# Attention-input transpose moved from TensorE to a DMA transpose of 16-bit words, with a new merge step, renumbered semaphores and changed scheduling

A Trainium2 kernel in raw Bass, reviewed for correctness before it was run.

## The reference

~~~python
import numpy as np
import jax
import jax.numpy as jnp
def _softmax(x, axis=-1):
    return jax.nn.softmax(x, axis=axis)
def _gelu(x):
    return jax.nn.gelu(x, approximate=True)
def _silu(x):
    return jax.nn.silu(x)
def _sigmoid(x):
    return jax.nn.sigmoid(x)
def _layernorm(x, axis=-1, eps=1e-05):
    m = jnp.mean(x, axis=axis, keepdims=True)
    v = jnp.var(x, axis=axis, keepdims=True)
    return (x - m) / jnp.sqrt(v + eps)
def _scatter_add(tgt, idx, src, axis=0):
    return tgt.at[idx].add(src)
def _segment_sum(src, seg, n):
    return jax.ops.segment_sum(src, seg, n)
kernel_name = 'mk_macaron_d1_jaxref_r4_6b8d65'
def setup_inputs(seed: int=0):
    np.random.seed(seed)
    _w = jnp.asarray
    def _L0_attn_setup():
        import jax, jax.numpy as jnp
        import numpy as np
        EMBED = 256
        N_HEAD = 16
        HEAD_DIM = EMBED // N_HEAD
        key = jax.random.key(seed)
        ks = jax.random.split(key, 9)
        def xavier(k, shape, fan_in, fan_out):
            bound = float(np.sqrt(6.0 / (fan_in + fan_out)))
            return jax.random.uniform(k, shape, jnp.float32, -bound, bound)
        x = jax.random.normal(ks[0], (4, 512, EMBED), jnp.float32)
        wq = xavier(ks[1], (N_HEAD, EMBED, HEAD_DIM), EMBED, HEAD_DIM)
        wk = xavier(ks[2], (N_HEAD, EMBED, HEAD_DIM), EMBED, HEAD_DIM)
        wv = xavier(ks[3], (N_HEAD, EMBED, HEAD_DIM), EMBED, HEAD_DIM)
        bq = jnp.zeros((N_HEAD, 1, HEAD_DIM), jnp.float32)
        bk = jnp.zeros((N_HEAD, 1, HEAD_DIM), jnp.float32)
        bv = jnp.zeros((N_HEAD, 1, HEAD_DIM), jnp.float32)
        bnd = 1.0 / float(np.sqrt(EMBED))
        wo = jax.random.uniform(ks[4], (EMBED, EMBED), jnp.float32, -bnd, bnd)
        bo = jax.random.uniform(ks[5], (EMBED,), jnp.float32, -bnd, bnd)
        return {'x': x, 'wq': wq, 'bq': bq, 'wk': wk, 'bk': bk, 'wv': wv, 'bv': bv, 'wo': wo, 'bo': bo}
    _L0_attn_in = _L0_attn_setup()
    def _L0_ffn_setup():
        import jax, jax.numpy as jnp
        import numpy as np
        import math
        D_IN = 256
        FEATURES = (1024, 1024, 256)
        BATCH, SEQ = (8, 512)
        def _conn_dense(kernel_bool, x):
            w = jnp.where(kernel_bool, jnp.float32(1.0), jnp.float32(-1.0))
            return x @ w
        key = jax.random.key(seed)
        kx, kk0, kk1, kk2 = jax.random.split(key, 4)
        x = jax.random.normal(kx, (BATCH, SEQ, D_IN), dtype=jnp.float32)
        k0 = jax.random.randint(kk0, (2 * D_IN, FEATURES[0]), 0, 2).astype(jnp.bool_)
        k1 = jax.random.randint(kk1, (FEATURES[0], FEATURES[1]), 0, 2).astype(jnp.bool_)
        k2 = jax.random.randint(kk2, (FEATURES[1], FEATURES[2]), 0, 2).astype(jnp.bool_)
        s0 = jnp.asarray(1.0 / math.sqrt(2 * D_IN), dtype=jnp.float32)
        s1 = jnp.asarray(1.0 / math.sqrt(FEATURES[0]), dtype=jnp.float32)
        s2 = jnp.asarray(1.0 / math.sqrt(FEATURES[1]), dtype=jnp.float32)
        return {'x': x, 'k0': k0, 'k1': k1, 'k2': k2, 's0': s0, 's1': s1, 's2': s2}
    _L0_ffn_in = _L0_ffn_setup()
    _d = {'L0_attn_x': _L0_attn_in['x'], 'L0_attn_wq': _L0_attn_in['wq'], 'L0_attn_bq': _L0_attn_in['bq'], 'L0_attn_wk': _L0_attn_in['wk'], 'L0_attn_bk': _L0_attn_in['bk'], 'L0_attn_wv': _L0_attn_in['wv'], 'L0_attn_bv': _L0_attn_in['bv'], 'L0_attn_wo': _L0_attn_in['wo'], 'L0_attn_bo': _L0_attn_in['bo'], 'L0_ffn_k0': _L0_ffn_in['k0'], 'L0_ffn_k1': _L0_ffn_in['k1'], 'L0_ffn_k2': _L0_ffn_in['k2'], 'L0_ffn_s0': _L0_ffn_in['s0'], 'L0_ffn_s1': _L0_ffn_in['s1'], 'L0_ffn_s2': _L0_ffn_in['s2']}
    _x0 = _d['L0_attn_x']
    _d['L0_attn_x'] = jax.random.normal(jax.random.fold_in(jax.random.key(seed), 1), (2, 2048, 256), dtype=_x0.dtype)
    del _x0
    return _d
def reference(L0_attn_x, L0_attn_wq, L0_attn_bq, L0_attn_wk, L0_attn_bk, L0_attn_wv, L0_attn_bv, L0_attn_wo, L0_attn_bo, L0_ffn_k0, L0_ffn_k1, L0_ffn_k2, L0_ffn_s0, L0_ffn_s1, L0_ffn_s2):
    def _L0_attn_ref(x, wq, bq, wk, bk, wv, bv, wo, bo):
        import jax, jax.numpy as jnp
        import numpy as np
        EMBED = 256
        N_HEAD = 16
        HEAD_DIM = EMBED // N_HEAD
        q = jnp.einsum('bsd,hde->bhse', x, wq) + bq
        k = jnp.einsum('bsd,hde->bhse', x, wk) + bk
        v = jnp.einsum('bsd,hde->bhse', x, wv) + bv
        scale = 1.0 / jnp.sqrt(jnp.asarray(q.shape[-1], q.dtype))
        scores = jax.nn.softmax(jnp.einsum('bhse,bhte->bhst', q, k) * scale, axis=-1)
        att = jnp.einsum('bhst,bhte->bhse', scores, v)
        b, h, s, e = att.shape
        att = att.transpose(0, 2, 1, 3).reshape(b, s, h * e)
        return att @ wo.T + bo
    def _L0_ffn_ref(x, k0, k1, k2, s0, s1, s2):
        import jax, jax.numpy as jnp
        import numpy as np
        import math
        D_IN = 256
        FEATURES = (1024, 1024, 256)
        BATCH, SEQ = (8, 512)
        def _conn_dense(kernel_bool, x):
            w = jnp.where(kernel_bool, jnp.float32(1.0), jnp.float32(-1.0))
            return x @ w
        h = jnp.concatenate([x, -x], axis=-1)
        h = s0 * _conn_dense(k0, h)
        h = jax.nn.relu(h) * 2
        h = s1 * _conn_dense(k1, h)
        h = jax.nn.relu(h) * 2
        h = s2 * _conn_dense(k2, h)
        return h
    x = L0_attn_x
    x = x + 0.5 * _L0_ffn_ref(_layernorm(x, axis=-1), L0_ffn_k0, L0_ffn_k1, L0_ffn_k2, L0_ffn_s0, L0_ffn_s1, L0_ffn_s2)
    x = x + _L0_attn_ref(_layernorm(x, axis=-1), L0_attn_wq, L0_attn_bq, L0_attn_wk, L0_attn_bk, L0_attn_wv, L0_attn_bv, L0_attn_wo, L0_attn_bo)
    x = x + 0.5 * _L0_ffn_ref(_layernorm(x, axis=-1), L0_ffn_k0, L0_ffn_k1, L0_ffn_k2, L0_ffn_s0, L0_ffn_s1, L0_ffn_s2)
    return x
_drawn_inputs = setup_inputs
def setup_inputs(seed=0):
    import zlib
    import numpy as np
    out = dict(_drawn_inputs(seed))
    spreads = {'L0_attn_bq': (0.0, 0.8), 'L0_attn_bk': (0.0, 0.8), 'L0_attn_bv': (0.0, 0.1)}
    factors = {'L0_attn_bo': 2.754}
    for name, (base, spread) in spreads.items():
        noise = np.random.default_rng([zlib.crc32(name.encode()), seed]).standard_normal(out[name].shape)
        drawn = base * np.exp(spread * noise) if base else spread * noise
        out[name] = jnp.asarray(drawn.astype(out[name].dtype))
    for name, factor in factors.items():
        out[name] = (out[name] * factor).astype(out[name].dtype)
    return out
~~~

## The kernel before

This version passed the check below.

Parts that the change does not touch are left out, as marked.

~~~python
import math
from contextlib import ExitStack
from dataclasses import dataclass, replace
import concourse.bass as bass
from concourse import mybir
F32 = mybir.dt.float32
F16 = mybir.dt.float16
BF16 = mybir.dt.bfloat16
U8 = mybir.dt.uint8
I32 = mybir.dt.int32
ACT = mybir.ActivationFunctionType
ALU = mybir.AluOpType
AX = mybir.AxisListType
P = 128
BANK = 512
EPS = 1e-5
@dataclass
class Step:
    kind: str
    u: int = 0
    m: int = 0
    on_act: bool = True
# ... lines 23 to 28 left out
    dve: int = 0
    hi_dve: int = 0
    free_act: int = 0
    free_dve: int = 0
    mate: object = None
    def last(self):
        return self.hi == self.n
FILLS = {
    "turn_x": (4, 0.75, (1, 1), (0, 2)),
    "turn_at": (4, 0.75, (1, 0), (0, 1)),
    "l1": (4, 1, (1, 1), (0, 2)),
    "l2": (16, 1, (1, 1), (0, 2)),
    "l3": (32, 0.5, (0, 1), (0, 1)),
    "qk": (2, 4, (1, 1), (0, 2)),
    "gqk": (2, 4, (1, 0), (1, 0)),
    "sq": (1, 1, (0, 1), (0, 1)),
    "v": (4, 2, (0, 2), (0, 2)),
    "out": (4, 2, (0, 1), (0, 1)),
    "range": (1, 1, (0, 3), (0, 3)),
# ... lines 48 to 62 left out
def build(nc, x, wq, bq, wk, bk, wv, bv, wo_t, bo, k0, k1, k2, s0, s1, s2, out):
# ... lines 64 to 80 left out
    SAFE_SCORE = 60.0
    score_scale = float(hd) ** -0.5
    SAFE_NORMS = 0.98 * SAFE_SCORE * 2.0 / score_scale
    QK_SCALE = 1024.0
    RING = 4
    PROB_SLOTS = 8
    GROUP = 4
# ... lines 88 to 91 left out
    WHOLE = [0, 1, 2, 3, 5, 6, 7]
    SHARED = [5, 6, 7]
    O_BANK = 4
    def projections(u):
        return [Step("qk", u, n) for n in range(2 * kd)] + [Step("v", u, m) for m in range(2)]
    def squares(u, pair):
        return [Step("sq", u, 2 * pair), Step("sq", u, 2 * pair + 1)]
    def norm_turn(kind, u):
        steps = [Step("norm", u, kind), Step("xn", u, kind)]
        if kind != 1 and u:
            steps += [Step("split", u), Step("flip", u)]
        return steps
    def turns(kind, u):
        return [Step(kind, u, k) for k in range(kd)]
    def from_attention(u):
        return ([Step("fetch", u, half) for half in range(kd)],
                [Step("heads", u, c) for c in range(kd * tpb)], [Step("out", u, m) for m in range(2)])
    def layers(u, ahead, behind):
        steps, divide, project = [], [], []
        after = behind is not None and behind < blocks
# ... lines 112 to 116 left out
            if ahead >= blocks:
                fetch, divide, project = from_attention(ahead)
                steps += fetch
        early = after and behind % qblocks == qblocks - 1
        first = 4 if u < blocks else 2
        for m in range(kh):
            if m == 2 and ahead is not None and ahead < blocks:
                steps += norm_turn(0, ahead)
            if early and m == first:
                steps += turns("turn_at", behind)
            if early and m == first + 2:
                steps += projections(behind)
                if behind == qblocks - 1:
                    steps.append(Step("stage"))
            if project and m == kh - 2:
                steps += project + norm_turn(2, ahead)
            steps.append(Step("l2", u, m))
            if m in (1, 3):
                steps += divide[2 * m - 2:2 * m + 2]
        if after and not early:
            steps += turns("turn_at", behind)
        steps.append(Step("l3", u, 0))
        if after:
            if not early:
                steps += projections(behind)
            steps += squares(behind, 0)
        if behind == blocks:
            steps.append(Step("range", blocks - 1))
        steps.append(Step("l3", u, 1))
        if after:
# ... lines 147 to 157 left out
    find = {}
    def lay(s, ring, on_act):
        s.on_act = on_act
        if s.kind in FILLS:
            numbers.lay(s, ring)
        find[s.kind, s.u, s.m] = s
        work.append(s)
    while not (side[0].kind == "l2" and side[0].u == qblocks + 1):
        lay(side.pop(0), WHOLE, True)
    scores_free = max(numbers.held[b][0] for b in range(4)), max(numbers.held[b][1] for b in range(4))
    PAIRS = {"l1": (4, 4), "l2": (5, 3), "qk": (1, 1), "v": (2, 2), "out": (2, 2)}
    PART = 10.5
    LONG = {"norm": 1.0, "xn": 0.3, "split": 0.4, "flip": 0.0, "heads": 0.26, "peak": 0.3}
    waiting = []
    def lay_idle(n):
        while side and side[0].kind not in FILLS:
            s = side[0]
            if s.kind == "fetch" and n <= group_steps * (block_groups * (s.u - blocks) + 2 * (s.m + 1)):
                break
            side.pop(0)
            if s.kind in LONG:
                waiting.append(s)
            else:
                lay(s, SHARED, False)
    def lay_long(most):
        while waiting and LONG[waiting[0].kind] <= most:
            most -= LONG[waiting[0].kind]
            lay(waiting.pop(0), SHARED, False)
    def lay_pair(slots):
# ... lines 187 to 260 left out
        lay(side.pop(0), WHOLE, True)
    done_fast = (numbers.mm, numbers.act, numbers.dve)
    again_a, again_b = len(work), 0
    redo = 2 * blocks
    for i in range(blocks):
        if i + 1 < RING:
            lay(Step("load", redo + i), WHOLE, True)
    for i in range(blocks):
        u = redo + i
        for s in norm_turn(1, u) + turns("turn_at", u) + [Step("gqk", u, n) for n in range(2 * kd)] + [
                Step("v", u, 0), Step("v", u, 1)]:
            lay(s, WHOLE, True)
        lay(Step("load", u + RING - 1), WHOLE, True)
    again_b = len(work)
    done_inputs = (numbers.mm, numbers.act, numbers.dve)
    redo_out = redo + blocks
    for i in range(blocks):
        u = redo_out + i
        fetch, divide, project = from_attention(u)
# ... lines 280 to 282 left out
        if u + RING - 1 < redo_out + blocks:
            lay(Step("load", u + RING - 1), WHOLE, True)
    def block_of(u):
        return u % blocks
    changes_before, changes = {}, 0
    for s in work:
        if s.mate and s.last():
            changes_before[s.mm] = changes
            changes += 4 if s.kind in ("v", "out") else 2
    norm_no, place, read_before = {}, {}, {}
    readers = [0, find["l1", 0, kh - 1].mm]
    for s in work:
        if s.kind == "norm":
            norm_no[s.u, s.m] = len(norm_no)
            to = 0 if s.m == 1 or s.u == 0 else 1
            place[s.u, s.m], read_before[s.u, s.m] = to, readers[to]
            readers[to] = (find["l1", s.u, kh - 1] if to else find["turn_at" if s.m else "turn_x", s.u, kd - 1]).mm
    flip_no = {u: no for no, u in enumerate(s.u for s in work if s.kind == "flip")}
    stores, last_norm = {}, {}
    for s in work:
        if s.kind == "l3":
            stores[s.u] = 1
        if s.kind == "norm":
            last_norm[s.u] = norm_no[s.u, s.m]
    def stores_until(u):
        return 32 * sum(stores.get(v, 0) for v in range(u % RING, u + 1, RING))
    with ExitStack() as ctx:
        def sb(name, shape, dt):
            return ctx.enter_context(nc.sbuf_tensor(name, shape, dt))
        def sem(name):
            return ctx.enter_context(nc.semaphore(name))
        pe, dve, act, pool, sp = nc.tensor, nc.vector, nc.scalar, nc.gpsimd, nc.sync
        psum = ctx.enter_context(nc.psum_tensor("psum", [P, 8, BANK], F32))
# ... lines 316 to 348 left out
        root = sb("root", [P, 6, tpb], F32)
        root_i = sb("root_i", [P, 2, tpb], I32)
        rstd = sb("rstd", [P, 2, tpb], F32)
        norms = sb("norms", [P, 2, kd, blocks], F32)
        peak = sb("peak", [P, 2, kd], F32)
        flag_f = sb("flag_f", [P, 4], F32)
        flag = sb("flag", [1, 1], I32)
        table = sb("table", [1, 2], F32)
        xt = xn[:, 1].rearrange("p t d -> p (t d)").bitcast(F16).rearrange("p (h k t) -> p h k t", h=2, k=kd)
        raw_words = prob[:, :, :, :].rearrange("p s h c -> p (s h c)")
        n0, n1, n2 = 2 * kd * hidden // 4, kh * hidden // 4, kh * dim // 4
        assert n0 + n1 + n2 <= PROB_SLOTS * 2 * BANK
        k0_raw = raw_words[:, 0:n0].bitcast(U8).rearrange("p (k n) -> p k n", k=2 * kd)
        k1_raw = raw_words[:, n0:n0 + n1].bitcast(U8).rearrange("p (k n) -> p k n", k=kh)
        k2_raw = raw_words[:, n0 + n1:n0 + n1 + n2].bitcast(U8).rearrange("p (k n) -> p k n", k=kh)
        def internal(name, shape, dt):
            return nc.dram_tensor(name, shape, dt, kind="Internal").ap()
        x1_dram = internal("x1_rows", (tokens, dim), F32)
        q_dram = internal("q_halves", (dim, 2, 2, tokens), F16)
# ... lines 368 to 377 left out
        piece_out = [sem(f"piece_out{n}") for n in range(2 * kd)]
        staged = [sem(f"staged{n}") for n in range(2)]
        o_out = [sem(f"o_out{n}") for n in range(2)]
        att_in = [sem(f"att_in{n}") for n in range(kd)]
        consts, scal_done, table_seed, table_ready = (
            sem(n) for n in ("consts", "scal_done", "table_seed", "table_ready"))
        w0_done, w1_act, w1_dve, w2_done, qk_scaled = (
            sem(n) for n in ("w0_done", "w1_act", "w1_dve", "w2_done", "qk_scaled"))
        mm_done, act_done, dve_done = sem("mm_done"), sem("act_done"), sem("dve_done")
        ln, ln_x, split, flipped, squared, peaked, bo_added, halves = (
            sem(n) for n in ("ln", "ln_x", "split", "flipped", "squared", "peaked", "bo_added", "halves"))
        qk_sem, exp_sem, pv_sem = sem("qk"), sem("exp"), sem("pv")
        o_copied, den_inv, att_ready = sem("o_copied"), sem("den_inv"), sem("att_ready")
        g_zero, g_in, g_pe, g_max, g_mout, g_mrow, g_exp, g_pv, g_o = (
            sem(n) for n in ("g_zero", "g_in", "g_pe", "g_max", "g_mout", "g_mrow", "g_exp", "g_pv", "g_o"))
        g_out = [sem(f"g_out{n}") for n in range(2)]
        CONSTS = 6
        IDENT = 3
        SCALARS = 10
        WEIGHTS_IN = 16 * 10
        LN_STEPS = 2 * tpb + 14
        STAGE = 16 * 2 * 2
        O_MOVE = 16 * 2 * GROUP
        O_ZEROED = 1
# ... lines 402 to 407 left out
        def wait_hi(engine, s):
            if s.on_act:
                engine.wait_ge(act_done, s.act)
            else:
                engine.wait_ge(dve_done, s.hi_dve)
# ... lines 413 to 459 left out
        def pool_scalars():
# ... lines 461 to 463 left out
            pool.wait_ge(scal_done, 2)
            pool.tensor_tensor(scal[:, 6:9], scal[:, 6:9], scal[:, 3:6], ALU.subtract).then_inc(scal_done, 1)
            pool.wait_ge(scal_done, 3)
            w1_factor = ACT1_SCALE / ACT0_SCALE
# ... lines 468 to 509 left out
                    pe_fill(s)
        def pe_fill(s):
            u, m, bank = s.u, s.m, s.bank
            if s.lo == 0:
                if s.free_act:
                    pe.wait_ge(act_done, s.free_act)
                if s.free_dve:
                    pe.wait_ge(dve_done, s.free_dve)
            for j in range(s.lo, s.hi):
                if s.kind in ("turn_x", "turn_at"):
                    n = norm_no[u, 1 if s.kind == "turn_at" else 0 if u < blocks else 2]
                    if j == 0 and m == 0:
                        pe.wait_ge(ln_x, tpb * (n + 1))
                        pe.wait_ge(consts, IDENT)
                    mm = pe.transpose(psum[:, bank, j * P:(j + 1) * P], xn[:, 0, j, m * P:(m + 1) * P], ident[:])
                elif s.kind == "l1":
                    half, k = divmod(j, kd)
                    if u and m == 0 and j == 0:
                        pe.wait_ge(flipped, 16 * (flip_no[u] + 1))
                    if u == 0 and m == 0 and half == 0:
                        wait_hi(pe, find["turn_x", u, k])
                        pe.wait_ge(w0_done, k + 1)
                    if u == 0 and m == kh // 2 and j < kd:
                        pe.wait_ge(w0_done, kd + k + 1)
                    if u == 0 and m == 0 and half == 1:
                        pe.wait_ge(dve_done, find["turn_x", u, k].dve)
                    mm = pe.matmul(psum[:, bank, :], w0[:, k, m * P:(m + 1) * P], xt[:, half, k, :],
                                   start=(j == 0), stop=(j == s.n - 1))
                elif s.kind == "l2":
                    half, k = divmod(j, kh)
                    if m == 0 and half == 0:
                        wait_hi(pe, find["l1", u, k])
                        if u == 0 and k % 2 == 0:
                            pe.wait_ge(w1_act, k // 2 + 1)
                        if u == 0 and k % 2 == 1:
                            pe.wait_ge(w1_dve, k // 2 + 1)
                    if m == 0 and half == 1:
                        pe.wait_ge(dve_done, find["l1", u, k].dve)
                    mm = pe.matmul(psum[:, bank, :], w1[:, k, m * P:(m + 1) * P], (h0_hi, h0_lo)[half][:, k, :],
                                   start=(j == 0), stop=(j == s.n - 1))
                elif s.kind == "l3":
                    t, jj = divmod(j, 2 * kh)
                    half, k = divmod(jj, kh)
                    if m == 0 and t == 0 and half == 0:
                        wait_hi(pe, find["l2", u, k])
                        if u == 0:
                            pe.wait_ge(w2_done, 1)
                    if m == 0 and t == 0 and half == 1:
                        pe.wait_ge(dve_done, find["l2", u, k].dve)
                    tile = m * per_bank + t
                    mm = pe.matmul(psum[:, bank, t * dim:(t + 1) * dim], (h1_hi, h1_lo)[half][:, k, tile * P:(tile + 1) * P],
                                   w2[:, k, :], start=(jj == 0), stop=(jj == 2 * kh - 1))
                elif s.kind in ("qk", "gqk"):
                    if m == 0:
                        turn = find["turn_at", u, j]
                        if turn.on_act:
                            pe.wait_ge(act_done, turn.act)
                        else:
                            pe.wait_ge(dve_done, turn.dve)
                        pe.wait_ge(qk_scaled, 4)
                    w, half = (wq_sb, wk_sb)[m % 2], m // 2
                    mm = pe.matmul(psum[:, bank, :], w[:, j, half * P:(half + 1) * P], at[:, j, :],
                                   start=(j == 0), stop=(j == kd - 1))
                elif s.kind == "sq":
                    pe.wait_ge(squared, 2 * kd * u + m + 1)
                    pe.wait_ge(consts, CONSTS)
                    mm = pe.matmul(psum[:, bank, :], head_ones[:], square[:, m % 2, :], start=True, stop=True)
                elif s.kind in ("v", "out"):
# ... lines 578 to 584 left out
                elif s.kind == "range":
                    pe.wait_ge(peaked, 3)
                    mm = pe.transpose(psum[0:1, bank, 0:P], flag_f[:, kd:kd + 1], ident[:])
            if s.last():
                mm.then_inc(mm_done, 1)
        def out_no(u):
            return u - blocks if u < redo else u - redo_out + blocks
        def ready_after(u, m):
            return 2 * tpb * out_no(u) + tpb + per_bank * (m + 1)
        def pe_pair(s):
            u, n = s.u, s.mate.n
            if s.lo == 0:
                for bank in (s, s.mate):
                    if bank.free_act:
                        pe.wait_ge(act_done, bank.free_act)
                    if bank.free_dve:
                        pe.wait_ge(dve_done, bank.free_dve)
            wide = s.kind in ("v", "out")
            length = kd if wide else n
            for i in range(s.lo, s.hi):
                part, turned = (i // (2 * length), i // length % 2) if wide else (0, i // length)
                j = i % length
                if turned and j == 0:
                    pe.wait_ge(halves, changes_before[s.mm] + 2 * (part + 1))
                term, k = (0, j) if wide or s.kind == "qk" else divmod(j, n // 2)
                if not turned:
                    if s.kind == "l1" and s.m == 0 and i == 0:
                        pe.wait_ge(flipped, 16 * (flip_no[u] + 1))
                    elif s.kind == "l2" and s.m == 0:
                        before = find["l1", u, k]
                        if term == 0:
                            wait_hi(pe, before)
                        else:
                            pe.wait_ge(dve_done, before.dve)
                    elif s.kind == "qk" and s.m == 0:
                        pe.wait_ge(dve_done, find["turn_at", u, k].dve)
                        pe.wait_ge(qk_scaled, 4)
                    elif s.kind == "out" and i == 0:
                        pe.wait_ge(att_ready, ready_after(u, 1))
                for bank, first in ((s, 0), (s.mate, 1)):
                    r, m = (first + turned + part) % 2, bank.m
                    rows, cols = slice(64 * r, 64 * r + 64), slice(m * P, (m + 1) * P)
                    to = psum[:, bank.bank, :]
                    if s.kind == "l1":
                        w, a = w0[rows, k, cols], xt[rows, term, k, :]
# ... lines 630 to 639 left out
                    if i == 2 * n - 1:
                        mm.then_inc(mm_done, 1)
                    elif not turned and j == length - 1:
                        mm.then_inc(halves, 1)
        def pe_scores(n, tile, pair):
            g, tp = divmod(n, group_steps)
# ... lines 646 to 655 left out
        def pe_values(n):
            g, tp = divmod(n, group_steps)
            b, g4 = g // (qblocks * block_groups), g % block_groups
            for tile in range(2):
                t = 2 * tp + tile
                if t == 0:
                    pe.wait_ge(o_copied, O_ZEROED + g)
                    pe.wait_ge(dve_done, find["v", (b + 1) * qblocks - 1, 1].dve)
                for j in range(GROUP):
                    e = 4 * n + 2 * tile + j // 2
# ... lines 666 to 670 left out
        def pe_attention(n):
            if n == 0:
                pe.wait_ge(act_done, scores_free[0])
                pe.wait_ge(dve_done, scores_free[1])
            if n % group_steps == 0:
                g = n // group_steps
                pe.wait_ge(staged[g % 2], STAGE * (g // 2 + 1))
        def act_steps(steps):
            for s in steps:
                u, m, bank = s.u, s.m, s.bank
                if s.kind == "att":
                    act_attention(s.u)
                elif s.kind == "w1":
                    act_w1()
                elif not s.on_act or s.kind not in FILLS or not s.last():
                    continue
                elif s.kind == "turn_x":
                    act.wait_ge(mm_done, s.mm)
                    act.activation(xt[:, 0, m, :], psum[:, bank, :], ACT.Copy).then_inc(act_done, 1)
                elif s.kind == "turn_at":
                    act.wait_ge(mm_done, s.mm)
                    act.activation(at[:, m, :], psum[:, bank, :], ACT.Copy).then_inc(act_done, 1)
                elif s.kind in ("l1", "l2"):
                    hi = (h0_hi if s.kind == "l1" else h1_hi)[:, m, :]
                    act.wait_ge(mm_done, s.mm)
                    act.activation(hi, psum[:, bank, :], ACT.Relu).then_inc(act_done, 1)
                elif s.kind == "qk":
                    act.wait_ge(qk_scaled, 4)
                    act.wait_ge(mm_done, s.mm)
                    if u:
                        act.wait_ge(piece_out[m], pieces_out(m, u))
                    bias = (bq_sb, bk_sb)[m % 2][:, m // 2:m // 2 + 1]
                    act.activation(piece[:, m, 0, :], psum[:, bank, :], ACT.Identity, bias=bias).then_inc(act_done, 1)
                elif s.kind == "gqk":
                    act.wait_ge(mm_done, s.mm)
                    if u > redo:
                        act.wait_ge(piece_out[m], pieces_out(m, blocks) + 16 * (u - redo))
                    else:
                        act.wait_ge(piece_out[m], pieces_out(m, blocks))
                    bias = (bq_sb, bk_sb)[m % 2][:, m // 2:m // 2 + 1]
                    act.activation(g_piece(m), psum[:, bank, :], ACT.Identity, bias=bias).then_inc(act_done, 1)
        def act_attention(n):
            for tile in range(2):
# ... lines 714 to 720 left out
        def dve_steps(steps):
            for s in steps:
                u, m, bank = s.u, s.m, s.bank
                if s.kind == "o":
                    dve_o(s.u)
                elif s.kind == "norm":
                    dve_norm(s)
                elif s.kind == "xn":
                    dve_xn(s)
                elif s.kind == "split":
                    dve_split(s)
                elif s.kind == "heads":
                    dve_heads(s)
                elif s.kind == "peak":
                    dve_peak()
                elif s.kind == "w0":
                    dve_w0(m)
                elif s.kind == "w1":
                    dve_w1()
                elif s.kind not in FILLS or not s.last():
                    continue
                elif s.kind == "turn_x":
                    if s.on_act:
                        dve.wait_ge(act_done, s.act)
                    else:
                        dve.wait_ge(mm_done, s.mm)
                        dve.tensor_copy(xt[:, 0, m, :], psum[:, bank, :]).then_inc(dve_done, 1)
                        dve.wait_ge(dve_done, s.hi_dve)
                    dve.tensor_tensor(xt[:, 1, m, :], psum[:, bank, :], xt[:, 0, m, :], ALU.subtract).then_inc(dve_done, 1)
                elif s.kind == "turn_at":
                    if not s.on_act:
                        dve.wait_ge(mm_done, s.mm)
                        dve.tensor_copy(at[:, m, :], psum[:, bank, :]).then_inc(dve_done, 1)
                elif s.kind in ("l1", "l2"):
                    hi, lo = (h0_hi, h0_lo) if s.kind == "l1" else (h1_hi, h1_lo)
                    if s.on_act:
                        dve.wait_ge(act_done, s.act)
                    else:
                        dve.wait_ge(mm_done, s.mm)
                        dve.tensor_scalar(hi[:, m, :], psum[:, bank, :], 0.0, None, ALU.max).then_inc(dve_done, 1)
                        dve.wait_ge(dve_done, s.hi_dve)
                    dve.scalar_tensor_tensor(lo[:, m, :], psum[:, bank, :], 0.0, hi[:, m, :], ALU.max, ALU.subtract
                                             ).then_inc(dve_done, 1)
                elif s.kind == "l3":
                    xs = x_sb[:, u % RING, m * per_bank:(m + 1) * per_bank, :].rearrange("p a b -> p (a b)")
                    dve.wait_ge(mm_done, s.mm)
                    dve.scalar_tensor_tensor(xs, psum[:, bank, :], out_factor, xs, ALU.mult, ALU.add).then_inc(dve_done, 1)
                elif s.kind == "qk":
                    bias = (bq_sb, bk_sb)[m % 2][:, m // 2:m // 2 + 1]
                    dve.wait_ge(qk_scaled, 4)
                    if s.on_act:
                        dve.wait_ge(act_done, s.act)
                    else:
                        dve.wait_ge(mm_done, s.mm)
                        dve.wait_ge(piece_out[m], pieces_out(m, u))
                        dve.tensor_scalar(piece[:, m, 0, :], psum[:, bank, :], bias, None, ALU.add).then_inc(dve_done, 1)
                        dve.wait_ge(dve_done, s.hi_dve)
                    dve.scalar_tensor_tensor(piece[:, m, 1, :], psum[:, bank, :], bias, piece[:, m, 0, :],
                                             ALU.add, ALU.subtract).then_inc(dve_done, 1)
                elif s.kind == "sq":
                    dve.wait_ge(mm_done, s.mm)
                    dve.reduce_max(norms[:, m % 2, m // 2, u:u + 1], psum[:, bank, :], AX.X).then_inc(dve_done, 1)
                elif s.kind == "v":
                    dve.wait_ge(mm_done, s.mm)
                    for t in range(per_bank):
                        dve.tensor_tensor(v_sb[:, block_of(u) * tpb + m * per_bank + t, :, 0:hd],
                                          psum[:, bank, t * dim:(t + 1) * dim].rearrange("p (h e) -> p h e", e=hd),
                                          bv_sb[:].rearrange("p (h e) -> p h e", e=hd), ALU.add).then_inc(dve_done, 1)
                elif s.kind == "out":
                    xs = x_sb[:, u % RING, m * per_bank:(m + 1) * per_bank, :].rearrange("p a b -> p (a b)")
                    dve.wait_ge(bo_added, out_no(u) + 1)
                    dve.wait_ge(mm_done, s.mm)
                    dve.tensor_tensor(xs, psum[:, bank, :], xs, ALU.add).then_inc(dve_done, 1)
                elif s.kind == "range":
                    dve_range(s)
        def dve_norm(s):
            u, n = s.u, norm_no[s.u, s.m]
            m, base = moment[:, n % 2], LN_STEPS * n
            if s.m == 2:
                dve.wait_ge(dve_done, find["out", u, 1].dve)
            elif s.m == 1 and u < blocks:
                dve.wait_ge(dve_done, find["l3", u, 1].dve)
            elif u:
                dve.wait_ge(x_in[u % RING], 16 * x_loads(u))
            for t in range(tpb):
                if u == 0:
                    dve.wait_ge(x0_in[t], 16)
                dve.bn_stats(stats[:, t, :], x_sb[:, u % RING, t, :]).then_inc(ln, 1)
            dve.wait_ge(ln, base + tpb)
            for t in range(tpb):
                dve.bn_aggr(m[:, t, :], stats[:, t, :]).then_inc(ln, 1)
            dve.wait_ge(ln, base + 2 * tpb)
            var, minus_half, square_y, factor = (root[:, k, :] for k in range(4))
            dve.tensor_scalar(var, m[:, :, 1], EPS, None, ALU.add).then_inc(ln, 1)
            dve.wait_ge(ln, base + 2 * tpb + 1)
            dve.tensor_scalar(root_i[:, 0, :], var.bitcast(I32), 1, None, ALU.logical_shift_right).then_inc(ln, 1)
            dve.tensor_scalar(minus_half, var, -0.5, None, ALU.mult).then_inc(ln, 1)
            dve.wait_ge(ln, base + 2 * tpb + 3)
            dve.tensor_scalar(root_i[:, 1, :], root_i[:, 0, :], -1.0, float(0x5f3759df), ALU.mult, ALU.add).then_inc(ln, 1)
            y = root_i[:, 1, :].bitcast(F32)
            for k in range(3):
                at_k = base + 2 * tpb + 4 + 3 * k
                dve.wait_ge(ln, at_k)
                dve.tensor_tensor(square_y, y, y, ALU.mult).then_inc(ln, 1)
                if k == 2 and n == 0:
                    dve.wait_ge(scal_done, SCALARS)
                if k == 2:
                    dve.tensor_scalar(root[:, 5, :], y, 1.0 if s.m == 1 else scal[:, 12:13], None, ALU.mult
                                      ).then_inc(ln, 1)
                    y, at_k = root[:, 5, :], at_k + 1
                dve.wait_ge(ln, at_k + 1)
                dve.tensor_tensor(factor, square_y, minus_half, ALU.mult).then_inc(ln, 1)
                dve.wait_ge(ln, at_k + 2)
                to = rstd[:, n % 2, :] if k == 2 else root[:, 4, :] if k == 0 else root_i[:, 0, :].bitcast(F32)
                dve.scalar_tensor_tensor(to, factor, 1.5, y, ALU.add, ALU.mult).then_inc(ln, 1)
                y = to
        def dve_xn(s):
            u, n = s.u, norm_no[s.u, s.m]
            dve.wait_ge(ln, LN_STEPS * (n + 1))
            if read_before[u, s.m]:
                dve.wait_ge(mm_done, read_before[u, s.m])
            for t in range(tpb):
                dve.tensor_scalar(xn[:, place[u, s.m], t, :], x_sb[:, u % RING, t, :], moment[:, n % 2, t, 0:1],
                                  rstd[:, n % 2, t:t + 1], ALU.subtract, ALU.mult).then_inc(ln_x, 1)
        def dve_split(s):
            rows = xn[:, 1].rearrange("p t (k d) -> p k t d", k=kd)
            dve.wait_ge(ln_x, tpb * (norm_no[s.u, 0 if s.u < blocks else 2] + 1))
            dve.tensor_copy(xs[:, 0], rows).then_inc(split, 1)
            dve.wait_ge(split, 2 * flip_no[s.u] + 1)
            dve.tensor_tensor(xs[:, 1], rows, xs[:, 0], ALU.subtract).then_inc(split, 1)
        def dve_heads(s):
            half, c = divmod(s.m, tpb)
            no = out_no(s.u)
            cols = slice(c * P, (c + 1) * P)
            dve.wait_ge(att_in[half], 16 * 2 * (no + 1))
            dve.reciprocal(den_t[:, half, cols], den_t[:, half, cols]).then_inc(den_inv, 1)
            dve.wait_ge(den_inv, 2 * tpb * no + s.m + 1)
            dve.tensor_tensor(att_t[:, half, cols], att_t[:, half, cols], den_t[:, half, cols], ALU.mult
                              ).then_inc(att_ready, 1)
# ... lines 860 to 864 left out
        def dve_peak():
            dve.wait_ge(dve_done, find["sq", blocks - 1, 2 * kd - 1].dve)
            dve.tensor_reduce(peak[:], norms[:], AX.X, ALU.max).then_inc(peaked, 1)
            dve.wait_ge(peaked, 1)
            dve.tensor_tensor(flag_f[:, 0:kd], peak[:, 0, :], peak[:, 1, :], ALU.add).then_inc(peaked, 1)
            dve.wait_ge(peaked, 2)
            dve.reduce_max(flag_f[:, kd:kd + 1], flag_f[:, 0:kd], AX.X).then_inc(peaked, 1)
        def dve_range(s):
            dve.wait_ge(mm_done, s.mm)
            dve.reduce_max(flag_f[0:1, 0:1], psum[0:1, s.bank, 0:P], AX.X).then_inc(dve_done, 1)
            dve.wait_ge(dve_done, s.dve - 2)
# ... lines 876 to 879 left out
        def pool_steps(steps):
            for s in steps:
                u, m = s.u, s.m
                if s.kind == "qk" and s.last():
                    wait_hi(pool, s)
                    if 2 * kd * u + m >= 2:
                        v, k = (u, m - 2) if m >= 2 else (u - 1, m + 2)
                        pool.wait_ge(mm_done, find["sq", v, k].mm)
                    pool.tensor_tensor(square[:, m % 2, :], piece[:, m, 0, :], piece[:, m, 0, :], ALU.mult
                                       ).then_inc(squared, 1)
                elif s.kind == "fetch" and m == 0:
                    pool.wait_ge(x_in[u % RING], 16 * x_loads(u))
                    pool.tensor_tensor(x_sb[:, u % RING], x_sb[:, u % RING],
                                       bo_sb[:].unsqueeze(1).broadcast_to((P, tpb, dim)), ALU.add).then_inc(bo_added, 1)
        def sp_steps(steps):
            for s in steps:
# ... lines 896 to 899 left out
                        if g + 1 < groups:
                            sp_stage(g + 1)
                elif s.kind == "o":
                    sp_o(u)
                elif s.kind == "stage":
                    sp_stage(u)
                elif s.kind == "load":
                    sp_load(u)
                elif s.kind == "flip":
                    sp.wait_ge(split, 2 * (flip_no[u] + 1))
                    sp.dma_start(xt.rearrange("p h k (t r) -> p (h k t) r", r=P), xs[:].rearrange("p h k t d -> p (h k t d)"),
                                 transpose=True).then_inc(flipped, 16)
                elif s.kind == "fetch":
                    sp_fetch(u, m)
                elif s.kind not in FILLS or not s.last():
                    continue
                elif s.kind == "qk":
                    sp.wait_ge(dve_done, s.dve)
                    dims, columns = slice(m // 2 * P, (m // 2 + 1) * P), slice(u * BANK, (u + 1) * BANK)
                    if m % 2:
# ... lines 920 to 923 left out
                elif s.kind == "gqk":
                    i = block_of(u)
                    sp.wait_ge(act_done, s.act)
                    sp.dma_start(gqk_dram[m % 2, m // 2 * P:(m // 2 + 1) * P, i * BANK:(i + 1) * BANK], g_piece(m)
                                 ).then_inc(piece_out[m], 16)
# ... lines 929 to 933 left out
        def sp_load(u):
            old = u - RING
            if old >= 0:
                if stores_until(old):
                    sp.wait_ge(x_out[old % RING], stores_until(old))
                sp.wait_ge(ln_x, tpb * (last_norm[old] + 1))
            if u >= blocks:
                i = block_of(u)
# ... lines 942 to 970 left out
        def sp_fetch(u, half):
# ... lines 972 to 976 left out
            else:
                for n in range(2):
                    sp.wait_ge(g_out[n], 16 * heads * qblocks * batches)
            if no:
                before = find["out", u - 1 if u != redo_out else redo - 1, 1]
# ... lines 982 to 995 left out
        G_IN = 16 * 2
        G_PE = key_tiles + 1 + key_tiles * qblocks
        G_MAX = key_tiles + 1
# ... lines 999 to 1140 left out
def kernel(**inputs):
# ... lines 1142 to 1158 left out
    args = [nc.dram_tensor(n, v.shape, mybir.dt.from_np(v.dtype), kind="ExternalInput").ap()
            for n, v in arrays.items()]
    shape = a["attn_x"].shape
    result = nc.dram_tensor("out_y", shape, F32, kind="ExternalOutput").ap()
# ... lines 1163 to 1166 left out
~~~

## The change

The normalised rows that feed the q, k and v projections were transposed on TensorE through PSUM and copied to `at`. The change takes that work off TensorE and the PSUM banks. VectorE splits each fp32 row into its two 16-bit words in `xs`, the existing DMA transpose turns both halves back into `xn[:, 0]`, and a new `merge` step interleaves the words into `at`. Splits and flips of all kinds share one numbering, so `xs` and the `flipped` semaphore serve both users in turn.

~~~diff
--- before.py
+++ after.py
@@ -6,8 +6,9 @@
 F32 = mybir.dt.float32
 F16 = mybir.dt.float16
 BF16 = mybir.dt.bfloat16
 U8 = mybir.dt.uint8
+U16 = mybir.dt.uint16
 I32 = mybir.dt.int32
 ACT = mybir.ActivationFunctionType
 ALU = mybir.AluOpType
 AX = mybir.AxisListType
@@ -34,9 +35,8 @@
     def last(self):
         return self.hi == self.n
 FILLS = {
     "turn_x": (4, 0.75, (1, 1), (0, 2)),
-    "turn_at": (4, 0.75, (1, 0), (0, 1)),
     "l1": (4, 1, (1, 1), (0, 2)),
     "l2": (16, 1, (1, 1), (0, 2)),
     "l3": (32, 0.5, (0, 1), (0, 1)),
     "qk": (2, 4, (1, 1), (0, 2)),
@@ -97,10 +97,10 @@
     def squares(u, pair):
         return [Step("sq", u, 2 * pair), Step("sq", u, 2 * pair + 1)]
     def norm_turn(kind, u):
         steps = [Step("norm", u, kind), Step("xn", u, kind)]
-        if kind != 1 and u:
-            steps += [Step("split", u), Step("flip", u)]
+        if kind == 1 or u:
+            steps += [Step("split", u, kind), Step("flip", u, kind)]
         return steps
     def turns(kind, u):
         return [Step(kind, u, k) for k in range(kd)]
     def from_attention(u):
@@ -122,9 +122,9 @@
         for m in range(kh):
             if m == 2 and ahead is not None and ahead < blocks:
                 steps += norm_turn(0, ahead)
             if early and m == first:
-                steps += turns("turn_at", behind)
+                steps.append(Step("merge", behind))
             if early and m == first + 2:
                 steps += projections(behind)
                 if behind == qblocks - 1:
                     steps.append(Step("stage"))
@@ -133,9 +133,9 @@
             steps.append(Step("l2", u, m))
             if m in (1, 3):
                 steps += divide[2 * m - 2:2 * m + 2]
         if after and not early:
-            steps += turns("turn_at", behind)
+            steps.append(Step("merge", behind))
         steps.append(Step("l3", u, 0))
         if after:
             if not early:
                 steps += projections(behind)
@@ -166,9 +166,9 @@
         lay(side.pop(0), WHOLE, True)
     scores_free = max(numbers.held[b][0] for b in range(4)), max(numbers.held[b][1] for b in range(4))
     PAIRS = {"l1": (4, 4), "l2": (5, 3), "qk": (1, 1), "v": (2, 2), "out": (2, 2)}
     PART = 10.5
-    LONG = {"norm": 1.0, "xn": 0.3, "split": 0.4, "flip": 0.0, "heads": 0.26, "peak": 0.3}
+    LONG = {"norm": 1.0, "xn": 0.3, "split": 0.4, "flip": 1.0, "merge": 0.4, "heads": 0.26, "peak": 0.3}
     waiting = []
     def lay_idle(n):
         while side and side[0].kind not in FILLS:
             s = side[0]
@@ -266,9 +266,9 @@
         if i + 1 < RING:
             lay(Step("load", redo + i), WHOLE, True)
     for i in range(blocks):
         u = redo + i
-        for s in norm_turn(1, u) + turns("turn_at", u) + [Step("gqk", u, n) for n in range(2 * kd)] + [
+        for s in norm_turn(1, u) + [Step("merge", u)] + [Step("gqk", u, n) for n in range(2 * kd)] + [
                 Step("v", u, 0), Step("v", u, 1)]:
             lay(s, WHOLE, True)
         lay(Step("load", u + RING - 1), WHOLE, True)
     again_b = len(work)
@@ -288,17 +288,17 @@
     for s in work:
         if s.mate and s.last():
             changes_before[s.mm] = changes
             changes += 4 if s.kind in ("v", "out") else 2
-    norm_no, place, read_before = {}, {}, {}
-    readers = [0, find["l1", 0, kh - 1].mm]
+    norm_no, place, read_before, last_read = {}, {}, {}, find["l1", 0, kh - 1].mm
     for s in work:
         if s.kind == "norm":
             norm_no[s.u, s.m] = len(norm_no)
-            to = 0 if s.m == 1 or s.u == 0 else 1
-            place[s.u, s.m], read_before[s.u, s.m] = to, readers[to]
-            readers[to] = (find["l1", s.u, kh - 1] if to else find["turn_at" if s.m else "turn_x", s.u, kd - 1]).mm
-    flip_no = {u: no for no, u in enumerate(s.u for s in work if s.kind == "flip")}
+            place[s.u, s.m] = 0 if s.m == 1 or s.u == 0 else 1
+            if place[s.u, s.m]:
+                read_before[s.u], last_read = last_read, find["l1", s.u, kh - 1].mm
+    flip_no = {(s.u, s.m): no for no, s in enumerate(s for s in work if s.kind == "flip")}
+    merge_no = {u: no for no, u in enumerate(s.u for s in work if s.kind == "merge")}
     stores, last_norm = {}, {}
     for s in work:
         if s.kind == "l3":
             stores[s.u] = 1
@@ -354,8 +354,11 @@
         flag_f = sb("flag_f", [P, 4], F32)
         flag = sb("flag", [1, 1], I32)
         table = sb("table", [1, 2], F32)
         xt = xn[:, 1].rearrange("p t d -> p (t d)").bitcast(F16).rearrange("p (h k t) -> p h k t", h=2, k=kd)
+        row_words = xn[:, 0].rearrange("p t d -> p (t d)").bitcast(U16).rearrange("p (t k d w) -> p w k t d", k=kd, d=P, w=2)
+        turned = xn[:, 0].rearrange("p t d -> p (t d)").bitcast(U16).rearrange("p (w k t) -> p w k t", w=2, k=kd)
+        at_words = at[:].rearrange("p k t -> p (k t)").bitcast(U16).rearrange("p (k t w) -> p w k t", k=kd, w=2)
         raw_words = prob[:, :, :, :].rearrange("p s h c -> p (s h c)")
         n0, n1, n2 = 2 * kd * hidden // 4, kh * hidden // 4, kh * dim // 4
         assert n0 + n1 + n2 <= PROB_SLOTS * 2 * BANK
         k0_raw = raw_words[:, 0:n0].bitcast(U8).rearrange("p (k n) -> p k n", k=2 * kd)
@@ -383,10 +386,10 @@
             sem(n) for n in ("consts", "scal_done", "table_seed", "table_ready"))
         w0_done, w1_act, w1_dve, w2_done, qk_scaled = (
             sem(n) for n in ("w0_done", "w1_act", "w1_dve", "w2_done", "qk_scaled"))
         mm_done, act_done, dve_done = sem("mm_done"), sem("act_done"), sem("dve_done")
-        ln, ln_x, split, flipped, squared, peaked, bo_added, halves = (
-            sem(n) for n in ("ln", "ln_x", "split", "flipped", "squared", "peaked", "bo_added", "halves"))
+        ln, ln_x, split, flipped, merged, squared, peaked, bo_added, halves = (
+            sem(n) for n in ("ln", "ln_x", "split", "flipped", "merged", "squared", "peaked", "bo_added", "halves"))
         qk_sem, exp_sem, pv_sem = sem("qk"), sem("exp"), sem("pv")
         o_copied, den_inv, att_ready = sem("o_copied"), sem("den_inv"), sem("att_ready")
         g_zero, g_in, g_pe, g_max, g_mout, g_mrow, g_exp, g_pv, g_o = (
             sem(n) for n in ("g_zero", "g_in", "g_pe", "g_max", "g_mout", "g_mrow", "g_exp", "g_pv", "g_o"))
@@ -515,18 +518,17 @@
                     pe.wait_ge(act_done, s.free_act)
                 if s.free_dve:
                     pe.wait_ge(dve_done, s.free_dve)
             for j in range(s.lo, s.hi):
-                if s.kind in ("turn_x", "turn_at"):
-                    n = norm_no[u, 1 if s.kind == "turn_at" else 0 if u < blocks else 2]
+                if s.kind == "turn_x":
                     if j == 0 and m == 0:
-                        pe.wait_ge(ln_x, tpb * (n + 1))
+                        pe.wait_ge(ln_x, tpb)
                         pe.wait_ge(consts, IDENT)
                     mm = pe.transpose(psum[:, bank, j * P:(j + 1) * P], xn[:, 0, j, m * P:(m + 1) * P], ident[:])
                 elif s.kind == "l1":
                     half, k = divmod(j, kd)
                     if u and m == 0 and j == 0:
-                        pe.wait_ge(flipped, 16 * (flip_no[u] + 1))
+                        pe.wait_ge(flipped, 16 * (flip_no[u, 0 if u < blocks else 2] + 1))
                     if u == 0 and m == 0 and half == 0:
                         wait_hi(pe, find["turn_x", u, k])
                         pe.wait_ge(w0_done, k + 1)
                     if u == 0 and m == kh // 2 and j < kd:
@@ -559,14 +561,10 @@
                     tile = m * per_bank + t
                     mm = pe.matmul(psum[:, bank, t * dim:(t + 1) * dim], (h1_hi, h1_lo)[half][:, k, tile * P:(tile + 1) * P],
                                    w2[:, k, :], start=(jj == 0), stop=(jj == 2 * kh - 1))
                 elif s.kind in ("qk", "gqk"):
-                    if m == 0:
-                        turn = find["turn_at", u, j]
-                        if turn.on_act:
-                            pe.wait_ge(act_done, turn.act)
-                        else:
-                            pe.wait_ge(dve_done, turn.dve)
+                    if m == 0 and j == 0:
+                        pe.wait_ge(merged, 2 * (merge_no[u] + 1))
                         pe.wait_ge(qk_scaled, 4)
                     w, half = (wq_sb, wk_sb)[m % 2], m // 2
                     mm = pe.matmul(psum[:, bank, :], w[:, j, half * P:(half + 1) * P], at[:, j, :],
                                    start=(j == 0), stop=(j == kd - 1))
@@ -608,17 +606,17 @@
                     pe.wait_ge(halves, changes_before[s.mm] + 2 * (part + 1))
                 term, k = (0, j) if wide or s.kind == "qk" else divmod(j, n // 2)
                 if not turned:
                     if s.kind == "l1" and s.m == 0 and i == 0:
-                        pe.wait_ge(flipped, 16 * (flip_no[u] + 1))
+                        pe.wait_ge(flipped, 16 * (flip_no[u, 0 if u < blocks else 2] + 1))
                     elif s.kind == "l2" and s.m == 0:
                         before = find["l1", u, k]
                         if term == 0:
                             wait_hi(pe, before)
                         else:
                             pe.wait_ge(dve_done, before.dve)
-                    elif s.kind == "qk" and s.m == 0:
-                        pe.wait_ge(dve_done, find["turn_at", u, k].dve)
+                    elif s.kind == "qk" and s.m == 0 and i == 0:
+                        pe.wait_ge(merged, 2 * (merge_no[u] + 1))
                         pe.wait_ge(qk_scaled, 4)
                     elif s.kind == "out" and i == 0:
                         pe.wait_ge(att_ready, ready_after(u, 1))
                 for bank, first in ((s, 0), (s.mate, 1)):
@@ -686,11 +684,8 @@
                     continue
                 elif s.kind == "turn_x":
                     act.wait_ge(mm_done, s.mm)
                     act.activation(xt[:, 0, m, :], psum[:, bank, :], ACT.Copy).then_inc(act_done, 1)
-                elif s.kind == "turn_at":
-                    act.wait_ge(mm_done, s.mm)
-                    act.activation(at[:, m, :], psum[:, bank, :], ACT.Copy).then_inc(act_done, 1)
                 elif s.kind in ("l1", "l2"):
                     hi = (h0_hi if s.kind == "l1" else h1_hi)[:, m, :]
                     act.wait_ge(mm_done, s.mm)
                     act.activation(hi, psum[:, bank, :], ACT.Relu).then_inc(act_done, 1)
@@ -728,8 +723,10 @@
                 elif s.kind == "xn":
                     dve_xn(s)
                 elif s.kind == "split":
                     dve_split(s)
+                elif s.kind == "merge":
+                    dve_merge(s)
                 elif s.kind == "heads":
                     dve_heads(s)
                 elif s.kind == "peak":
                     dve_peak()
@@ -746,12 +743,8 @@
                         dve.wait_ge(mm_done, s.mm)
                         dve.tensor_copy(xt[:, 0, m, :], psum[:, bank, :]).then_inc(dve_done, 1)
                         dve.wait_ge(dve_done, s.hi_dve)
                     dve.tensor_tensor(xt[:, 1, m, :], psum[:, bank, :], xt[:, 0, m, :], ALU.subtract).then_inc(dve_done, 1)
-                elif s.kind == "turn_at":
-                    if not s.on_act:
-                        dve.wait_ge(mm_done, s.mm)
-                        dve.tensor_copy(at[:, m, :], psum[:, bank, :]).then_inc(dve_done, 1)
                 elif s.kind in ("l1", "l2"):
                     hi, lo = (h0_hi, h0_lo) if s.kind == "l1" else (h1_hi, h1_lo)
                     if s.on_act:
                         dve.wait_ge(act_done, s.act)
@@ -836,19 +829,38 @@
                 y = to
         def dve_xn(s):
             u, n = s.u, norm_no[s.u, s.m]
             dve.wait_ge(ln, LN_STEPS * (n + 1))
-            if read_before[u, s.m]:
-                dve.wait_ge(mm_done, read_before[u, s.m])
+            if place[u, s.m]:
+                dve.wait_ge(mm_done, read_before[u])
+            elif u and merge_no[u]:
+                dve.wait_ge(merged, 2 * merge_no[u])
+            elif s.m == 1:
+                dve.wait_ge(mm_done, find["turn_x", 0, kd - 1].mm)
             for t in range(tpb):
                 dve.tensor_scalar(xn[:, place[u, s.m], t, :], x_sb[:, u % RING, t, :], moment[:, n % 2, t, 0:1],
                                   rstd[:, n % 2, t:t + 1], ALU.subtract, ALU.mult).then_inc(ln_x, 1)
         def dve_split(s):
-            rows = xn[:, 1].rearrange("p t (k d) -> p k t d", k=kd)
-            dve.wait_ge(ln_x, tpb * (norm_no[s.u, 0 if s.u < blocks else 2] + 1))
-            dve.tensor_copy(xs[:, 0], rows).then_inc(split, 1)
-            dve.wait_ge(split, 2 * flip_no[s.u] + 1)
-            dve.tensor_tensor(xs[:, 1], rows, xs[:, 0], ALU.subtract).then_inc(split, 1)
+            no = flip_no[s.u, s.m]
+            dve.wait_ge(ln_x, tpb * (norm_no[s.u, s.m] + 1))
+            if no:
+                dve.wait_ge(flipped, 16 * no)
+            if s.m == 1:
+                for w in range(2):
+                    dve.tensor_copy(xs[:, w].bitcast(U16), row_words[:, w]).then_inc(split, 1)
+            else:
+                rows = xn[:, 1].rearrange("p t (k d) -> p k t d", k=kd)
+                dve.tensor_copy(xs[:, 0], rows).then_inc(split, 1)
+                dve.wait_ge(split, 2 * no + 1)
+                dve.tensor_tensor(xs[:, 1], rows, xs[:, 0], ALU.subtract).then_inc(split, 1)
+        def dve_merge(s):
+            no = merge_no[s.u]
+            dve.wait_ge(flipped, 16 * (flip_no[s.u, 1] + 1))
+            if no:
+                before = s.u - 1 if s.u != redo else blocks - 1
+                dve.wait_ge(mm_done, find["v", before, 1].mm)
+            for w in range(2):
+                dve.tensor_copy(at_words[:, w], turned[:, w]).then_inc(merged, 1)
         def dve_heads(s):
             half, c = divmod(s.m, tpb)
             no = out_no(s.u)
             cols = slice(c * P, (c + 1) * P)
@@ -905,10 +917,11 @@
                     sp_stage(u)
                 elif s.kind == "load":
                     sp_load(u)
                 elif s.kind == "flip":
-                    sp.wait_ge(split, 2 * (flip_no[u] + 1))
-                    sp.dma_start(xt.rearrange("p h k (t r) -> p (h k t) r", r=P), xs[:].rearrange("p h k t d -> p (h k t d)"),
+                    sp.wait_ge(split, 2 * (flip_no[u, m] + 1))
+                    to = turned.bitcast(F16) if m == 1 else xt
+                    sp.dma_start(to.rearrange("p h k (t r) -> p (h k t) r", r=P), xs[:].rearrange("p h k t d -> p (h k t d)"),
                                  transpose=True).then_inc(flipped, 16)
                 elif s.kind == "fetch":
                     sp_fetch(u, m)
                 elif s.kind not in FILLS or not s.last():
~~~

## The check

The check is the build for the chip, then a run in the instruction-level simulator with its race detector on. The run must end, and the outputs must be finite and agree with the reference within bounds. The ways it can end:

A. it passes
B. a data race: two accesses to the same memory (SBUF, PSUM or DRAM) that nothing orders, a PSUM bank conflict among them
C. a semaphore race: a wait that different increments can meet, or an increment or clear that is not ordered with a wait and can change what the wait sees
D. deadlock or hang: instructions wait on each other for ever, whether the build finds the cycle, the simulator stops, or the run times out
E. NaN or inf turns up in an output or on the way
F. wrong values: finite, but they differ from the reference by more than the check allows
G. a read of memory that was never written or still holds another tile's data, or an access out of bounds
H. the build refuses the kernel: no space, an operand or instruction that the hardware rules do not allow, or a check of the builder such as low-precision accumulation
I. the chip stops the program with an error

## The review, before the run

Sizes used below: `kd` = 2, `tpb` = 4, 8 blocks, 512 tokens per block.

**Layout.** `row_words[:, w]` is [128, 2, 4, 128], with word w of `xn[r, t, k*128+d]` at steps 256, 512 and 2. It matches `xs[:, w]`. The flip transposes each 128-column chunk, so `turned[d, w, k, t*128+r]` holds that word. `at_words[:, w]` then places it at `at[d, k, t*128+r]`, as the old transpose did. `turned` holds 2·2·512 = 2048 words, exactly `xn[:, 0]`.

**Numerics.** The copies are uint16 to uint16. The Trainium skill's VectorE page says integers convert through fp32 and are exact below 2^24, so all 65,536 patterns survive. `at` is bit-identical to the normalised rows.

**`xs`.** Split number `no` waits `flipped >= 16*no`, so every earlier DMA has finished reading. The flip waits `2 * (flip_no[u, m] + 1)`. Both split branches increment `split` twice.

**`flipped`.** Flip n+1 needs split n+1, which needs flip n complete. Only one transpose is in flight, so increments cannot mix and no two transpose streams overlap.

**`xn[:, 0]`.**
- The flip overwrites it only after both split copies have read it.
- The next `dve_xn` there waits `merged >= 2*merge_no[u]`, which covers all earlier merges.
- Block 0 kind 1 waits for the last `turn_x` matmul instead.
- Block 0 kind 0 is the first write and needs no wait.

**`xn[:, 1]` / `xt`.** `read_before[u]` and `last_read` keep the old chain for place 1. Each u has one such norm, so keying by u alone is enough.

**`at`.** `merge` waits `find["v", before, 1].mm`. TensorE runs in order and v follows qk or gqk, so all earlier readers are done. For `redo`, `before` is block 7. TensorE waits `2 * (merge_no[u] + 1)` at the first qk or gqk matmul. That covers both words and both k. The v matmuls follow in program order.

**The two merge copies.** They run back to back on one engine and write interleaved but disjoint halfwords, so they share no byte.

**Numbering.** `l1` looks up kind 0 or 2 and the merge looks up kind 1. All these keys exist, including `redo` and `redo_out`. `pe.wait_ge(ln_x, tpb)` for `turn_x` is right because that norm is number 0.

**Deadlock.** In `layers`, the order is norm/xn/split/flip(1, behind), then norm_turn(0, ahead), then merge(behind), then projections. Each new VectorE wait on a DMA refers to a flip earlier in that order. The next kind-1 `dve_xn` comes after the previous merge. LONG steps leave `waiting` first in, first out, so merge cannot pass flip. The remaining question is whether unseen `lay_pair` keeps a qk fill behind a waiting merge. It already had to keep `out` behind `heads` and `l1` behind `norm`/`flip`, so the rule should be general. Projections for block 7 must also be laid before the second batch's attention. Raising `flip` to 1.0 can hold a flip back in `waiting` a little longer, but slack looks sufficient.

**Build.** There is no new buffer and one new semaphore. The bitcasts are of equal size or on contiguous flat views. The DMA keeps the same fp16 shape as the existing flip.

**Least trust: `turned.bitcast(F16)` in the flip.** Low words of fp32 are almost random. About 1 in 32 has fp16's all-ones exponent, so the transpose carries NaN and inf patterns under a float dtype. A DMA transpose reorders bytes and does no arithmetic. Every VectorE access to these words is U16, and TensorE sees only the rebuilt fp32. It would fail only if the simulator checks float DMA data for finiteness. Nothing visible shows that it does, and nothing rules it out.

Chances: A 0.60, B 0.06, C 0.02, D 0.08, E 0.15, F 0.03, G 0.02, H 0.03, I 0.01.

Forecast: A.

## The result

The version produced NaN or inf.

~~~text
NonfiniteError: xs has 4162 nan elements, 1.587677001953125%
~~~

## The repair

A later version passed the same check. Against the failing version:

~~~diff
--- before.py
+++ after.py
@@ -913,20 +913,20 @@
                             sp_stage(g + 1)
                 elif s.kind == "o":
                     sp_o(u)
                 elif s.kind == "stage":
                     sp_stage(u)
                 elif s.kind == "load":
                     sp_load(u)
                 elif s.kind == "flip":
                     sp.wait_ge(split, 2 * (flip_no[u, m] + 1))
-                    to = turned.bitcast(F16) if m == 1 else xt
-                    sp.dma_start(to.rearrange("p h k (t r) -> p (h k t) r", r=P), xs[:].rearrange("p h k t d -> p (h k t d)"),
+                    to, rows = (turned, xs[:].bitcast(U16)) if m == 1 else (xt, xs[:])
+                    sp.dma_start(to.rearrange("p h k (t r) -> p (h k t) r", r=P), rows.rearrange("p h k t d -> p (h k t d)"),
                                  transpose=True).then_inc(flipped, 16)
                 elif s.kind == "fetch":
                     sp_fetch(u, m)
                 elif s.kind not in FILLS or not s.last():
                     continue
                 elif s.kind == "qk":
                     sp.wait_ge(dve_done, s.dve)
                     dims, columns = slice(m // 2 * P, (m // 2 + 1) * P), slice(u * BANK, (u + 1) * BANK)
                     if m % 2:
~~~

## Why

The fault is the element type under which the flip reads `xs` when `m == 1`. In the failing version the lines are:

`to = turned.bitcast(F16) if m == 1 else xt`
`sp.dma_start(to.rearrange(...), xs[:].rearrange("p h k t d -> p (h k t d)"), transpose=True)`

The source is plain `xs[:]`. That is float16: the same DMA feeds `xt`, an F16 view, and the kind 0 and 2 split stores a float high part and remainder there.

For kind 1, `dve_split` stores something else: `dve.tensor_copy(xs[:, w].bitcast(U16), row_words[:, w])`. After both copies `xs` holds the raw 16-bit words of the fp32 rows, one word position in each half. These are not fp16 numbers.

**Order of events.** `dve_xn` writes the normalised rows to `xn[:, 0]`. The two split copies move their words into `xs` as U16. SP passes `sp.wait_ge(split, 2 * (flip_no[u, m] + 1))` and issues the transpose. The words of `xs` are then read as float16, and the simulator's finiteness check objects to the NaN patterns.

**Arithmetic.**
- 4162 elements at 1.587677001953125 % is 4162 of 262,144. That is 128 · 2 · 2 · 4 · 128, the whole of `xs`, which is the source operand of the flip. One split copy covers only half of that.
- The high word of an fp32 value, read as fp16, has an all-ones exponent only if the fp32 exponent field is at least 248, a magnitude of 2^121 or more. Normalised rows hold no such values.
- The low word is nearly random mantissa bits. About 1 in 32 of its 131,072 elements has the five exponent bits all set, or 4096. Almost all of those have a nonzero fraction and are NaN. The spread is about 63, so 4162 fits.

So the NaNs are not computed by any instruction. They are bit patterns of correct finite fp32 rows under the wrong type.

**The repair.** It changes only the flip:

`to, rows = (turned, xs[:].bitcast(U16)) if m == 1 else (xt, xs[:])`

For `m == 1` both sides of the DMA are now U16, so no element has a float reading. The same bytes move to the same places. Writing `to` and `rows` as one pair is only form: for kinds 0 and 2 the operands are unchanged. Splits, merges, semaphores and schedule are untouched, and that version passed, so none of them caused a failure.

The repair leaves the data alone and states its type truthfully. As far as the data goes it satisfies the check rather than correcting a value, since a transpose without a cast does no arithmetic.

**Not settled.** The message names the tensor but no instruction. The size of the count and the reach of the repair tie it to the flip. Which flip raised it, and whether the float destination view alone would also be refused, is not shown.

## On a chip

Probably only the checker objects. The Trainium skill's page on DMA describes the X-bar transpose as reordering data on the write side and lists casting as a separate feature, so an fp16-to-fp16 transpose should carry the bits through. No chip run is shown. That page gives the transpose's types as 2-byte, naming bf16 and fp16 on the ucode path, and does not name uint16; the repaired version's build took U16, but no chip run of it is shown either.

## The review in hindsight

The review found the exact place and the right rate, naming `turned.bitcast(F16)` in the flip as least trusted and giving "About 1 in 32". It still forecast A, with 0.15 for E. The step that went wrong is the weighing after "Nothing visible shows that it does, and nothing rules it out": it turned an open question into a pass on the ground that "A DMA transpose reorders bytes and does no arithmetic". That argument speaks to the output values. It does not settle a check for values met on the way, which E covers.

The review gave no count, though it did say that the transpose carries NaN patterns. 131,072 low words at 1 in 32 is about 4096 NaN patterns in one flip, so any finiteness check on that operand as float was sure to fire; what stayed open was whether such a check is made.

The code also held a hint. Every VectorE copy of the split words was deliberately U16: `xs[:, w].bitcast(U16)`, `row_words`, `turned` and `at_words`. The flip alone handled the split words as float, and even cast `turned` back to F16. The review listed the VectorE accesses as U16 and looked at the cast on `turned`, but it did not name the bare `xs[:]` source, which is what the tool reported.

Its checks of buffer order, semaphore counts, layout and scheduling agree with the passing run of the repaired version, which kept all of those lines.

## What to carry to other kernels

When a kernel splits floats into raw 16-bit words, follow those words through every instruction, DMAs included, and check that each operand that holds separate words, source and destination, has an integer type, and that the instruction accepts that type. The low 16 bits of fp32 data read as fp16, where those bits are close to random, give an all-ones exponent about once in 32 elements, so a single tile of ordinary finite data is enough to trip a finiteness check. When a buffer serves both float data and raw words, check the type at each use. An instruction that only moves bits still failed this check because of the type in which it read them.
